# A change to a kernel

A Trainium2 kernel in raw Bass. Each change is traced through the code before it is run; then its result is given, and at the end why.

## The inputs

From the reference program:

~~~python
kernel_name = 'mk_conv_seq_d4_conv_nchw512_r2_d8dd5d'
~~~

The reference program's inputs, by name, type and shape:

~~~text
x: float32 [16, 256, 32, 32]
L0_conv_Wq: float32 [128, 256]
L0_conv_bq: float32 [128]
L0_conv_Wk: float32 [128, 256]
L0_conv_bk: float32 [128]
L0_conv_Wv: float32 [128, 256]
L0_conv_bv: float32 [128]
L0_conv_Wr: float32 [256, 128]
L0_conv_br: float32 [256]
L0_conv_gamma: float32 [256]
L0_conv_beta: float32 [256]
L0_conv_running_mean: float32 [256]
L0_conv_running_var: float32 [256]
L1_conv_gn_scale: float32 [256]
L1_conv_gn_bias: float32 [256]
L1_conv_w_qkv: float32 [768, 256]
L1_conv_b_qkv: float32 [768]
L1_conv_w_proj: float32 [256, 256]
L1_conv_b_proj: float32 [256]
L2_conv_norm1_w: float32 [256]
L2_conv_norm1_b: float32 [256]
L2_conv_kv_w: float32 [512, 256]
L2_conv_kv_b: float32 [512]
L2_conv_norm2_w: float32 [256]
L2_conv_norm2_b: float32 [256]
L2_conv_out_w: float32 [256, 256]
L2_conv_out_b: float32 [256]
L3_conv_bias: float32 [256]
L3_conv_up_filter: float32 [12]
L3_conv_down_filter: float32 [12]
~~~

## The kernel

This version passes the check below. Parts that the changes do not touch are left out, as marked.

~~~python
from contextlib import ExitStack
import concourse.bass as bass
from concourse import mybir
ALU = mybir.AluOpType
ACT = mybir.ActivationFunctionType
AX_X = mybir.AxisListType.X
F32 = mybir.dt.float32
F32R = mybir.dt.float32r
B, C, H, W = 16, 256, 32, 32
P = 128
CT = C // P
N = H * W
HALF = N // 2
NT = N // P
CR = C // 2
Q4 = 4
HEADS, DH = 8, 32
GROUPS4 = HEADS // Q4
UNITS = GROUPS4 * 2
# ... lines 20 to 35 stand in the diff
STEPS = UNITS * NT
SIDE = {
    0: ["q1"], 1: ["k1"], 3: ["proj0"], 4: ["proj1"], 5: ["stats2a"], 6: ["stats2b", "v1"], 7: ["norm2a"],
    8: ["norm2b", "copy_x"], 9: ["kv0"], 10: ["kv1"], 11: ["kv2"], 12: ["kv3"], 13: ["kmax0"], 14: ["kmax1"],
    15: ["kmaxT", "rmax0"], 16: ["spread", "rmax1"], 17: ["l0q", "qe0"], 18: ["l0k", "qe1"], 19: ["l0v", "ksub0"],
    20: ["corr0", "kexp0", "ksub1"], 21: ["corr1", "kexp1"], 22: ["corr2", "corr3", "qn"], 23: ["soft0"],
# ... lines 42 to 52 stand in the diff
def beside(n, i, j):
    for name in SIDE.get(n, ()):
        if name == "copy_x" or name.startswith(OF_B) or (i is not None and not name.startswith(OF_J)) \
                or (j is not None and name.startswith(OF_J)):
            yield name
START = 1
class Signal:
    def __init__(self, sem, per_image, size=1):
        self.sem, self.per_image, self.size = sem, per_image, size
    def __call__(self, image, k):
        image, away = image if isinstance(image, tuple) else (image, 0)
        return image * (self.per_image * self.size) + ((away * self.per_image + k) * self.size + START)
def number(image):
    return image[0] + image[1] if isinstance(image, tuple) else image
def chain_kernel(nc, x, weights, vectors, rows, filters, consts, out):
    with ExitStack() as ctx:
        def sb(name, shape, dt=F32, over=None):
            return (over or ctx).enter_context(nc.sbuf_tensor(name, shape, dt))
        looped = []
        def signal(name, per_image, size=1):
            made = Signal(ctx.enter_context(nc.semaphore(name)), per_image, size)
            if per_image:
                looped.append(made)
            return made
        ps = ctx.enter_context(nc.psum_tensor("ps", [P, 8, HALF], F32))
        wq0 = sb("wq0", [P, CT, 3 * CR])
        wr0 = sb("wr0", [P, C])
        wqk1 = sb("wqk1", [P, CT, 4 * P])
        wv1 = sb("wv1", [P, CT, C])
        wp1 = sb("wp1", [P, CT, C])
# ... lines 83 to 98 stand in the diff
        mv = sb("mv", [P, 3, CT, 2])
        sq = sb("sq", [P, 3, CT])
        gm = sb("gm", [P, 3, CT, 2])
# ... lines 102 to 109 left out
        xn1 = sb("xn1", [P, CT, N])
        ks = sb("ks", [P, HEADS, N], F32R)
        qs = sb("qs", [P, UNITS, Q4, HALF], F32R)
# ... lines 113 to 120 left out
        prob = sb("prob", [P, 2, Q4, HALF])
        recs = sb("recs", [P, HALF])
        att1 = sb("att1", [P, GROUPS4, N])
        with ExitStack() as own:
            hi1 = sb("hi1", [P, 2, N], F32R, over=own)
            lo1 = sb("lo1", [P, 2, N], F32R, over=own)
        qT0 = sb("qT0", [P, H, 32])
        kT0 = sb("kT0", [P, H, 32])
        vT0 = sb("vT0", [P, W, 32])
        mx0 = sb("mx0", [P, 32])
# ... lines 131 to 140 stand in the diff
        y0 = e0
        yc0 = qT0
        xn2 = sb("xn2", [P, CT, N])
        o3 = xn2
        rmx = sb("rmx", [P, NT])
        qsum = sb("qsum", [P, NT])
        qrec = sb("qrec", [P, NT])
# ... lines 148 to 160 stand in the diff
        def vv(name):
            at, n = VEC[name]
            return vec[:, at:at + n]
        def both(at=6):
            return ps[:, at:at + 2, :].rearrange("p a n -> p (a n)")
        def gn_ps(n):
            return ps[:, 7 if n == 2 else 6, 0:2 * CT].rearrange("p (c s) -> p c s", s=2)
        consts_in = signal("consts_in", 0)
# ... lines 169 to 214 left out
        xn2_ok = signal("xn2_ok", 2)
# ... lines 216 to 231 left out
        ctx_mm = signal("ctx_mm", CT)
        crec_ok = signal("crec_ok", CT)
        ctx_ok = signal("ctx_ok", CT)
# ... lines 235 to 254 stand in the diff
            first()
            period(0, None, 1)
            with eng.Fori(1, B - 1) as b:
# ... lines 258 to 260 left out
        def copied(eng, n, *images):
            if n % 4 or not isinstance(images[0], tuple):
# ... lines 263 to 266 left out
            return [(copy, away) for _, away in images]
# ... lines 268 to 271 left out
        block = ctx.enter_context(nc.Block())
        @block.sync
        def _(sp):
# ... lines 275 to 281 stand in the diff
            def copy_x(b, i, j):
                if i is not None:
                    sp.wait_ge(xn2_ok.sem, xn2_ok(i, 2))
                sp.dma_start(xa[:, :, :], xb[:, :, :]).then_inc(xa_in.sem, 16)
                if j is not None:
                    sp.wait_ge(xa_in.sem, xa_in(b, 1))
                    load(j)
            def stack(b, before, g, part):
                sp.wait_ge(hi1_ok.sem, hi1_ok(b, 2 * (2 * g + part + 1)))
                sp.wait_ge(lo1_ok.sem, lo1_ok(b, 2 * (2 * g + part + 1)))
                if before is not None:
                    sp.wait_ge(s_mm.sem, s_mm(before, STEPS * Q4 // 2 * (g + 1)))
                for h in range(Q4):
                    for r, of in enumerate(((hi1, lo1, hi1), (hi1, hi1, lo1))[part]):
                        at = slice(DH * r, DH * r + DH)
                        src = of[DH * h:DH * h + DH, part, :]
                        if part:
                            sp.dma_start(ks[at, g * Q4 + h, :].bitcast(F32), src.bitcast(F32))\
                              .then_inc(stack_ok[g].sem, 16)
                        else:
                            sp.dma_start(qs[at, 2 * g:2 * g + 2, h, :].bitcast(F32),
                                         src.bitcast(F32).rearrange("p (a n) -> p a n", a=2))\
                              .then_inc(stack_ok[g].sem, 16)
            def rows_in(b, u):
                sp.wait_ge(row_ok.sem, row_ok(b, 2 * u + 1))
                sp.dma_start(qs[STACK:STACK + 1, u % UNITS, :, :].bitcast(F32), mrow[:, :].bitcast(F32))\
                    .then_inc(row_in.sem, 16)
            def store(i, ct):
                sp.wait_ge(o3_ok.sem, o3_ok(i, ct + 1))
                sp.dma_start(out[number(i), ct * P:(ct + 1) * P, :], o3[:, ct, :]).then_inc(stored.sem, 16)
            def side(name, b, i, j):
                if name == "copy_x":
                    copy_x(b, i, j)
                elif name in ("q1", "k1"):
# ... lines 316 to 322 stand in the diff
                for name in FIRST:
                    side(name, None, None, 0)
                rows_in(0, 0)
            def period(b, i, j):
                for n in range(STEPS):
                    b, i, j = copied(sp, n, b, i, j)
# ... lines 329 to 338 left out
            periods(sp, first, period, last)
            sp.wait_ge(stored.sem, stored(B, 0))
        @block.gpsimd
        def _(pool):
# ... lines 343 to 348 left out
            pool.wait_ge(consts_in.sem, 16 * len(loads))
            pool.tensor_scalar(inv0[:, :], vv("var"), EPS, None, ALU.add).then_inc(prep_p.sem, 1)
# ... lines 351 to 372 left out
        def _(dve):
            dve.wait_ge(consts_in.sem, 16 * len(loads))
            dve.wait_ge(prep_p.sem, PREP_P)
            done = 0
            def prepared(ins):
# ... lines 378 to 391 stand in the diff
            prepared(dve.tensor_tensor(add0[:, :], vv("br"), vv("mean"), ALU.subtract))
            dve.wait_ge(prep_v.sem, done)
            prepared(dve.tensor_tensor(add0[:, :], add0[:, :], inv0[:, :], ALU.mult))
            dve.wait_ge(prep_v.sem, done)
            dve.tensor_tensor(add0[:, :], add0[:, :], vv("beta"), ALU.add).then_inc(prep_v.sem, 1)
            assert done + 1 == PREP_V + 1, done
            dve.wait_ge(prep_v.sem, done + 1)
            def stepper(n, i, k):
                def step(ins):
                    nonlocal k
                    k += 1
                    ins.then_inc(gn_v[n].sem, 1)
# ... lines 404 to 406 left out
            def stats(n, i, src, ct):
                step, last = stepper(n, i, ct)
                for half in range(2):
                    ins = dve.bn_stats(st6[:, n, ct, half, :], src[:, ct, half * HALF:(half + 1) * HALF])
                step(ins)
# ... lines 412 to 415 left out
                for ct in range(CT):
                    ins = dve.bn_aggr(mv[:, n, ct, :], st6[:, n, ct, :, :])
                step(ins)
                last()
                step(dve.tensor_tensor(sq[:, n, :], mv[:, n, :, 0], mv[:, n, :, 0], ALU.mult))
                last()
                step(dve.tensor_tensor(mv[:, n, :, 1], mv[:, n, :, 1], sq[:, n, :], ALU.add))
            def variances(n, i):
# ... lines 424 to 427 left out
                step(dve.tensor_tensor(gsq[:, n, :], gm[:, n, :, 0], gm[:, n, :, 0], ALU.mult))
                step(dve.tensor_scalar(gve[:, n, :], gm[:, n, :, 1], EPS, None, ALU.add))
                last()
                step(dve.tensor_tensor(gve[:, n, :], gve[:, n, :], gsq[:, n, :], ALU.subtract))
            def factors(n, i, scale, bias):
                step, last = stepper(n, i, 9)
                dve.wait_ge(gn_p[n].sem, gn_p[n](i, 1))
                step(dve.tensor_tensor(ga[:, n, :], rstd[:, n, :], vv(scale), ALU.mult))
                last()
                step(dve.tensor_tensor(gma[:, n, :], gm[:, n, :, 0], ga[:, n, :], ALU.mult))
# ... lines 438 to 440 left out
            def apply_norm(n, dst, src, ok):
                for ct in range(CT):
                    dve.tensor_scalar(dst[:, ct, :], src[:, ct, :], ga[:, n, ct:ct + 1], gb[:, n, ct:ct + 1],
                                      ALU.mult, ALU.add).then_inc(ok.sem, 1)
            def turn(j, m):
                dst, pattern = ((qT0, "p (h w) -> p h w"), (kT0, "p (h w) -> p h w"), (vT0, "p (h w) -> p w h"))[m]
                dve.wait_ge(l0_sb.sem, l0_sb(j, m + 1))
                dve.transpose(dst[:, :, :], slots0[:, m % 2, :].rearrange(pattern, h=H)).then_inc(tr0.sem, 1)
# ... lines 449 to 456 left out
            def weights0(j):
                dve.wait_ge(exp0.sem, exp0(j, 1))
                dve.transpose(pT0, e0).then_inc(pT0_ok.sem, 1)
                dve.tensor_reduce(sum0[:, :], e0, AX_X, ALU.add).then_inc(sum0_ok.sem, 1)
                dve.wait_ge(sum0_ok.sem, sum0_ok(j, 1))
                dve.reciprocal(sum0[:, :], sum0[:, :]).then_inc(sum0_ok.sem, 1)
            def result0(j):
                dve.wait_ge(sum0_ok.sem, sum0_ok(j, 2))
                dve.wait_ge(av0.sem, av0(j, 1))
                dve.tensor_tensor(y0, ps[:, 6:8, :].rearrange("p a (c n) -> p (a c) n", n=32),
                                  sum0[:, :].unsqueeze(2).to_broadcast([P, 32, 32]), ALU.mult).then_inc(y0_ok.sem, 1)
# ... lines 468 to 470 left out
            def residual0(j, ct):
                dve.wait_ge(wr_mm.sem, wr_mm(j, ct + 1))
                dve.scalar_tensor_tensor(out=xb[:, ct, :], in0=both(), scalar=inv0[:, ct:ct + 1], in1=xb[:, ct, :],
                                         op0=ALU.mult, op1=ALU.add).then_inc(res0.sem, 1)
                dve.wait_ge(res0.sem, res0(j, ct + 1))
                dve.tensor_scalar(xb[:, ct, :], xb[:, ct, :], add0[:, ct:ct + 1], None, ALU.add).then_inc(x1_ok.sem, 1)
            def low(b, g, part):
                k = 2 * g + part
                for hf in range(2):
                    at = slice(hf * HALF, (hf + 1) * HALF)
# ... lines 481 to 484 left out
            def values_in(b, g):
                dve.wait_ge(v1_mm.sem, v1_mm(b, g + 1))
                for m in range(2):
                    dve.tensor_tensor(vo[:, 4 * m:4 * m + 4, g * Q4:(g + 1) * Q4, 0:DH],
                                      ps[:, 6 + m, :].rearrange("p (s h d) -> p s h d", s=4, d=DH),
                                      rowc[:, g * P:(g + 1) * P].rearrange("p (s h d) -> p s h d", s=1, d=DH)
                                      .to_broadcast([P, 4, Q4, DH]), ALU.add).then_inc(v1_ok.sem, 1)
            def max_steps(b, m, pair):
                k = 4 * (2 * (m % 2) + pair) + m % NT // 2
                for e in range(2):
                    at = Q4 * m + 2 * pair + e
                    dve.wait_ge(max_mm.sem, max_mm(b, at + 1))
# ... lines 497 to 506 left out
            def sums_joined(b, t):
                dve.wait_ge(row_mm.sem, row_mm(b, t + 1))
                dve.wait_ge(apart_ok.sem, apart_ok(b, t + 1))
                dve.tensor_tensor(apart[:, :, :], apart[:, :, :], sumh[:, t % 2, :, :], ALU.mult).then_inc(rec_ok.sem, 1)
                dve.wait_ge(rec_ok.sem, rec_ok(b, 3 * t + 1))
                dve.tensor_tensor(rsum[:, :], apart[:, :, 0], apart[:, :, 1], ALU.add).then_inc(rec_ok.sem, 1)
# ... lines 513 to 523 left out
            def normalise(b, u):
# ... lines 525 to 527 left out
                dve.tensor_tensor(att1[:, g, th * HALF:(th + 1) * HALF], ps[:, 4, :], recs[:, :],
                                  ALU.mult).then_inc(att_ok.sem, 1)
            def residual1(i, ct):
                dve.wait_ge(proj_mm.sem, proj_mm(i, ct + 1))
                dve.wait_ge(xa_in.sem, xa_in(i, 1))
                dve.scalar_tensor_tensor(out=xa[:, ct, :], in0=both(), scalar=v("b_proj", ct), in1=xa[:, ct, :],
                                         op0=ALU.add, op1=ALU.add).then_inc(x2_ok.sem, 1)
            def kv_in(i, m):
                if m == 0:
                    dve.memset(v2[:, :, C:C + 1], 1.0).then_inc(ones2.sem, 1)
                for t in (2 * m, 2 * m + 1):
                    dve.wait_ge(kv_mm.sem, kv_mm(i, t + 1))
                    dve.tensor_tensor(k2[:, t, :], ps[:, 6 + t % 2, 0:C], rowc[:, C:2 * C], ALU.add).then_inc(kv_ok.sem, 1)
                    dve.tensor_tensor(v2[:, t, 0:C], ps[:, 6 + t % 2, C:2 * C], rowc[:, 2 * C:3 * C],
                                      ALU.add).then_inc(kv_ok.sem, 1)
# ... lines 543 to 549 left out
            def q_maxima(m):
                at = slice(4 * m, 4 * m + 4)
                dve.tensor_reduce(rmx[:, at], k2[:, at, :], AX_X, ALU.max, negate=True).then_inc(rmx_ok.sem, 1)
            def k_maxima_joined(i):
                dve.wait_ge(cmt_mm.sem, cmt_mm(i, 1))
                dve.tensor_reduce(cmc[:, :], ps[:, 6, 0:C].rearrange("p (a n) -> p a n", a=CT), AX_X, ALU.max)\
                    .then_inc(cmc_ok.sem, 1)
            def spread_in(i):
                dve.wait_ge(cmb_mm.sem, cmb_mm(i, 1))
                dve.tensor_copy(cmx[:, :], ps[:, 7, 0:C]).then_inc(cmb_ok.sem, 1)
            def k_less_max(i, m):
                at = slice(4 * m, 4 * m + 4)
                dve.wait_ge(cmb_ok.sem, cmb_ok(i, 1))
                dve.wait_ge(qe_ok.sem, qe_ok(i, 4 * m + 4))
                dve.tensor_tensor(k2[:, at, :], k2[:, at, :], cmx[:, :].unsqueeze(1).to_broadcast([P, 4, C]),
                                  ALU.subtract).then_inc(ksub.sem, 1)
            def q_normalise(i):
# ... lines 567 to 569 left out
                for t in range(NT):
                    dve.tensor_scalar(qe[:, t, :], qe[:, t, :], qrec[:, t:t + 1], float(C) ** -0.5,
                                      ALU.mult, ALU.mult).then_inc(qn_ok.sem, 1)
            def context_in(i, ct):
                dve.wait_ge(ctx_mm.sem, ctx_mm(i, ct + 1))
                dve.reciprocal(crec[:, ct:ct + 1], ps[:, 6 + ct, C:C + 1]).then_inc(crec_ok.sem, 1)
                dve.wait_ge(crec_ok.sem, crec_ok(i, ct + 1))
                dve.tensor_scalar(ctx2[:, ct, :], ps[:, 6 + ct, 0:C], crec[:, ct:ct + 1], None,
                                  ALU.mult).then_inc(ctx_ok.sem, 1)
            def q_turned(i, m):
# ... lines 580 to 594 stand in the diff
                    turn(j, "qkv".index(name[2]))
                elif name == "soft0":
                    less_max(j)
                elif name == "soft2":
# ... lines 599 to 601 left out
                elif name in ("wr0", "wr1"):
                    residual0(j, digit)
# ... lines 604 to 618 left out
                elif name == "v0":
# ... lines 620 to 622 left out
                elif name in ("proj0", "proj1"):
                    residual1(i, digit)
# ... lines 625 to 630 left out
                elif name == "norm2b":
                    factors(1, i, "gn2_scale", "gn2_bias")
                    dve.wait_ge(stored.sem, stored(i, 0))
                    apply_norm(1, xn2, xa, xn2_ok)
                elif name.startswith("kv"):
                    kv_in(i, digit)
                elif name in ("kmax0", "kmax1"):
                    k_maxima(i, b, digit)
                elif name in ("rmax0", "rmax1"):
                    q_maxima(digit)
# ... lines 641 to 644 left out
                elif name in ("ksub0", "ksub1"):
                    k_less_max(i, digit)
                elif name == "qn":
                    q_normalise(i)
                elif name in ("context0", "context1"):
                    context_in(i, digit)
                elif name in ("qT0", "qT1"):
                    q_turned(i, digit)
                elif name in ("stats3a", "stats3b"):
                    ct = "ab".index(name[-1])
                    dve.wait_ge(o2_ok.sem, o2_ok(i, ct + 1))
                    stats(2, i, o2, ct)
                elif name == "norm3a":
                    variances(2, i)
                elif name == "norm3b":
# ... lines 660 to 667 stand in the diff
                for m in range(NT):
                    max_steps(0, m, 0)
                    max_steps(0, m, 1)
# ... lines 671 to 707 left out
        def _(act):
            act.wait_ge(consts_in.sem, 16 * len(loads))
            act.wait_ge(prep_v.sem, PREP_V + 1)
# ... lines 711 to 720 left out
            def sums(b, m, pair):
                k = 4 * (2 * (m % 2) + pair) + m % NT // 2
                for e in range(2):
                    at = Q4 * m + 2 * pair + e
                    bank = MAX_BANKS[at % 3]
                    act.wait_ge(max_ok.sem, max_ok(b, at + 1))
                    act.activation(ps[:, bank, :], ps[:, bank, :], ACT.Exp, bias=mxh[:, k, e:e + 1],
# ... lines 728 to 731 left out
            def qkv0(j, b, m):
# ... lines 733 to 737 left out
                act.activation(slots0[:, m % 2, :], both(), ACT.Identity, bias=v(("bq", "bk", "bv")[m]))\
                    .then_inc(l0_sb.sem, 1)
            def high(b, g, part):
                k = 2 * g + part
                for hf in range(2):
# ... lines 743 to 745 left out
                    act.activation(hi1[:, part, hf * HALF:(hf + 1) * HALF], ps[:, 6 + hf, :], ACT.Identity,
                                   bias=v("b_qk", k)).then_inc(hi1_ok.sem, 1)
            def side(name, b, i, j):
                digit = int(name[-1]) if name[-1].isdigit() else None
# ... lines 750 to 758 left out
                elif name in ("qe0", "qe1"):
                    act.wait_ge(rmx_ok.sem, rmx_ok(i, digit + 1))
                    for t in range(4 * digit, 4 * digit + 4):
                        act.activation(qe[:, t, :], k2[:, t, :], ACT.Exp, bias=rmx[:, t:t + 1],
                                       accum_out=qsum[:, t:t + 1]).then_inc(qe_ok.sem, 1)
                elif name in ("kexp0", "kexp1"):
                    at = slice(4 * digit, 4 * digit + 4)
                    act.wait_ge(ksub.sem, ksub(i, digit + 1))
                    act.activation(k2[:, at, :], k2[:, at, :], ACT.Exp).then_inc(ke_ok.sem, 1)
                elif name in ("o20", "o21"):
                    act.wait_ge(o2_mm.sem, o2_mm(i, digit + 1))
                    act.activation(o2[:, digit, :], both(), ACT.Copy).then_inc(o2_ok.sem, 1)
                elif name == "gelu":
                    act.wait_ge(gn_v[2].sem, gn_v[2](i, 12))
# ... lines 773 to 787 stand in the diff
                for m in range(NT + LEAD):
                    sums(0, m, 0)
                    sums(0, m, 1)
# ... lines 791 to 814 left out
        def _(pe):
            pe.wait_ge(consts_in.sem, 16 * len(loads))
            pe.wait_ge(prep_p.sem, PREP_P)
            pe.wait_ge(prep_v.sem, PREP_V + 1)
            def product(dst, pairs):
                for n, (lhsT, rhs) in enumerate(pairs):
                    ins = pe.matmul(dst, lhsT, rhs, start=(n == 0), stop=(n == len(pairs) - 1))
                return ins
            def both_halves(weights, src, signal):
                for hf in range(2):
                    ins = product(ps[:, 6 + hf, :], [(w, s[:, hf * HALF:(hf + 1) * HALF]) for w, s in zip(weights, src)])
                ins.then_inc(signal.sem, 1)
            def channel_tiles(t):
                return [t[:, ct, :] for ct in range(CT)]
# ... lines 829 to 859 left out
            def turn(b, t, joined=True):
# ... lines 861 to 866 left out
                pe.transpose(ps[0:8 * Q4, spread_bank(t), 0:P], stat[:, :, :].rearrange("p a k -> p (a k)"),
                             ident[:, :]).then_inc(row_mm.sem, 1)
            def spread(b, t):
                pe.wait_ge(row_ok.sem, row_ok(b, 2 * t + 2))
                for a in range(4):
                    ins = pe.matmul(ps[:, spread_bank(t), a * P:(a + 1) * P], pick[:, a, :], srow[:, :],
                                    start=True, stop=True)
                ins.then_inc(spread_mm.sem, 1)
            def values(b, n, i=None):
# ... lines 876 to 881 left out
                for h in range(Q4):
                    ins = pe.matmul(ps[DH * h:DH * h + DH, 4, :], vo[:, s, (u // 2) * Q4 + h, :],
                                    prob[:, n % 2, h, :], start=(s == 0), stop=(s == NT - 1))
                ins.then_inc(av_mm.sem, 1)
# ... lines 886 to 897 left out
            def scores0(i, j, q):
# ... lines 899 to 902 left out
                for c in range(8 * q, 8 * q + 8):
                    for r in range(Q4):
                        at = slice(32 * r, 32 * r + 32)
                        ins = pe.matmul(ps[at, 6 + c // 16, 32 * (c % 16):32 * (c % 16) + 32],
                                        qT0[at, :, c], kT0[at, :, c], start=True, stop=True)
                if q == Q4 - 1:
                    ins.then_inc(corr0.sem, 1)
            def values0(i, j, q):
# ... lines 911 to 916 left out
                for c in range(8 * q, 8 * q + 8):
                    for r in range(Q4):
                        at = slice(32 * r, 32 * r + 32)
                        ins = pe.matmul(ps[at, 6 + c // 16, 32 * (c % 16):32 * (c % 16) + 32],
                                        pT0[at, c, :], vT0[at, :, c], start=True, stop=True)
                if q == Q4 - 1:
                    ins.then_inc(av0.sem, 1)
# ... lines 924 to 931 left out
            def qk1(b, i, g, part):
# ... lines 933 to 937 left out
                elif part == 0:
                    pe.wait_ge(v1_ok.sem, v1_ok(b, 2))
                    if i is not None:
                        pe.wait_ge(o3_ok.sem, o3_ok(i, 0))
                for hf in range(2):
# ... lines 943 to 946 left out
                    product(ps[:, 6 + hf, :], [(wqk1[:, kt, k * P:(k + 1) * P], xn1[:, kt, hf * HALF:(hf + 1) * HALF])
                                               for kt in range(CT)]).then_inc(qk1_mm.sem, 1)
            def v1(b, i, g):
                if g == 1 and i is not None:
                    pe.wait_ge(x2_ok.sem, x2_ok(i, 2))
                for t in range(NT):
                    if t % 4 == 0:
                        pe.wait_ge(lo1_ok.sem, lo1_ok(b, 2 * (2 * g + 1) + t // 4 + 1))
                    ins = product(ps[:, 6 + t // 4, (t % 4) * P:(t % 4 + 1) * P],
                                  [(xn1[:, kt, t * P:(t + 1) * P], wv1[:, kt, g * P:(g + 1) * P]) for kt in range(CT)])
                ins.then_inc(v1_mm.sem, 1)
            def proj(b, i, ct):
                if ct == 0:
                    if b is not None:
                        pe.wait_ge(lo1_ok.sem, lo1_ok(b, 8))
                    else:
                        pe.wait_ge(o3_ok.sem, o3_ok(i, 0))
# ... lines 964 to 966 left out
                both_halves([wp1[:, kt, ct * P:(ct + 1) * P] for kt in range(CT)], channel_tiles(att1), proj_mm)
            def kv(i, m):
                if m == 0:
                    pe.wait_ge(xn2_ok.sem, xn2_ok(i, 2))
                for t in (2 * m, 2 * m + 1):
                    if t >= 2:
                        pe.wait_ge(kv_ok.sem, kv_ok(i, 2 * (t - 1)))
                    product(ps[:, 6 + t % 2, :],
                            [(xn2[:, kt, t * P:(t + 1) * P], wkv2[:, kt, :]) for kt in range(CT)]).then_inc(kv_mm.sem, 1)
            def maxima_turned(i):
                pe.wait_ge(cmx_ok.sem, cmx_ok(i, CT))
                for ct in range(CT):
                    ins = pe.transpose(ps[:, 6, ct * P:(ct + 1) * P], cmx[:, ct * P:(ct + 1) * P], ident[:, :])
                ins.then_inc(cmt_mm.sem, 1)
            def maxima_spread(i):
                pe.wait_ge(cmc_ok.sem, cmc_ok(i, 1))
                for ct in range(CT):
                    ins = pe.matmul(ps[:, 7, ct * P:(ct + 1) * P], cmc[:, ct:ct + 1].to_broadcast([P, P]),
                                    ident[:, :], start=True, stop=True)
                ins.then_inc(cmb_mm.sem, 1)
            def context(i, j, ct):
# ... lines 988 to 991 left out
                product(ps[:, 6 + ct, 0:C + 1],
                        [(k2[:, t, ct * P:(ct + 1) * P], v2[:, t, :]) for t in range(NT)]).then_inc(ctx_mm.sem, 1)
            def q_turned(i, j, m):
# ... lines 995 to 1000 left out
                for hf in range(2):
                    if m == 1:
                        pe.wait_ge(qc_ok.sem, qc_ok(i, 1 + hf))
                    for t in range(4):
                        ins = pe.transpose(ps[:, 6 + hf, t * P:(t + 1) * P], qe[:, 4 * hf + t, m * P:(m + 1) * P],
                                           ident[:, :])
                    ins.then_inc(qt_mm.sem, 1)
            def o2_product(i, j, ct):
                if ct == 0:
                    pe.wait_ge(qc_ok.sem, qc_ok(i, 4))
                    if j is not None:
                        pe.wait_ge(res0.sem, res0(j, 2))
# ... lines 1013 to 1065 stand in the diff
                    qkv0(b, i, j, "qkv".index(name[2]))
                elif name.startswith("corr"):
                    scores0(i, j, digit)
                elif name.startswith("av"):
                    values0(i, j, digit)
                elif name in ("wr0", "wr1"):
                    wr(i, j, digit)
# ... lines 1073 to 1080 left out
                elif name == "v0":
# ... lines 1082 to 1084 left out
                elif name in ("proj0", "proj1"):
                    proj(b, i, digit)
# ... lines 1087 to 1094 left out
                elif name.startswith("kv"):
                    kv(i, digit)
# ... lines 1097 to 1100 left out
                elif name in ("context0", "context1"):
                    context(i, j, digit)
                elif name in ("qT0", "qT1"):
                    q_turned(i, j, digit)
                elif name in ("o20", "o21"):
# ... lines 1106 to 1115 stand in the diff
                for m in range(NT):
                    max_products(0, m, 0)
                    max_products(0, m, 1)
# ... lines 1119 to 1150 left out
def kernel(x, **w):
    import numpy as np
    import concourse.bacc as bacc
    from concourse.bass_utils import run_bass_kernel_spmd
    def tiles(a):
        a = np.asarray(a)
        return np.ascontiguousarray(a.reshape(-1, P, a.shape[-1]).transpose(1, 0, 2))
    def toeplitz(taps, index):
        padded = np.concatenate([np.asarray(taps)[::-1], np.zeros(1, np.float32)])
        return padded[np.where((index >= 0) & (index < TAPS), index, TAPS)]
    a = {k: np.asarray(v) for k, v in w.items()}
    x = np.asarray(x)
    L0, L1, L2, L3 = "L0_conv_", "L1_conv_", "L2_conv_", "L3_conv_"
    arrays = {"x": np.ascontiguousarray(x.reshape(B, C, N))}
    arrays["wq0"] = tiles(np.concatenate([a[L0 + "Wq"], a[L0 + "Wk"], a[L0 + "Wv"]]).T)
    arrays["wr0"] = np.ascontiguousarray(a[L0 + "Wr"].T)
    qkv = a[L1 + "w_qkv"].reshape(GROUPS4, Q4, 3, DH, C)
    arrays["wqk1"] = tiles(qkv[:, :, 0:2].transpose(0, 2, 1, 3, 4).reshape(4 * P, C).T)
    arrays["wv1"] = tiles(qkv[:, :, 2].reshape(C, C).T)
    arrays["wp1"] = tiles(a[L1 + "w_proj"].T)
    arrays["wkv2"] = tiles(a[L2 + "kv_w"].T)
    arrays["wo2"] = tiles(a[L2 + "out_w"].T)
    b_qkv = a[L1 + "b_qkv"].reshape(GROUPS4, Q4, 3, DH)
    vectors = {"bq": a[L0 + "bq"], "bk": a[L0 + "bk"], "bv": a[L0 + "bv"], "br": a[L0 + "br"],
               "gamma": a[L0 + "gamma"], "beta": a[L0 + "beta"], "mean": a[L0 + "running_mean"],
# ... lines 1176 to 1195 stand in the diff
        for t in range(4):
            arrays["pick"][1, h, t, t, h] = 1.0
    arrays["pick"] = arrays["pick"].reshape(8 * Q4, 4, P)
    for name, size in (("avg8", 8), ("avg16", 16)):
        arrays[name] = np.kron(np.eye(P // size), np.full((size, size), 1.0 / size)).astype(np.float32)
    nc = bacc.Bacc("TRN2", target_bir_lowering=False, num_devices=1)
    ap = {k: nc.dram_tensor("in_" + k, t.shape, mybir.dt.from_np(t.dtype), kind="ExternalInput").ap()
          for k, t in arrays.items()}
    out = nc.dram_tensor("out", (B, C, N), F32, kind="ExternalOutput").ap()
    chain_kernel(nc, ap["x"], ap, ap["vectors"], ap["rows"], ap, ap, out)
    got = run_bass_kernel_spmd(nc, [{"in_" + k: t for k, t in arrays.items()}], core_ids=[0])
    return got.results[0]["out"].reshape(B, C, H, W)
~~~

## The check

Each version is built for the chip and then run in the instruction-level simulator with its race detector on. The run must end, and the outputs must be finite and agree with the reference within bounds. A version can fail by a data race, a semaphore race, a deadlock, NaN or inf, wrong values, a read of memory that it has not written, or a refusal by the build. The simulator fills memory that was never written with NaN and refuses most reads of bytes that still belong to an earlier tile.

## Change 1, to the kernel above

~~~diff
--- before.py
+++ after.py
@@ -20,16 +20,13 @@
 STACK = 3 * DH
 EPS = 1e-5
 UPH = 2 * H
-UPT = UPH // 2
 TAPS = 12
-REACH = 3
-WIN = 2 * REACH + 1
 ROOT2 = float(2.0 ** 0.5)
 SLOPE = 0.2
 VEC = {}
 for _name, _n in (("bq", 1), ("bk", 1), ("bv", 1), ("br", CT), ("gamma", CT), ("beta", CT), ("mean", CT), ("var", CT),
                   ("gn1_scale", CT), ("gn1_bias", CT), ("b_qk", 2 * GROUPS4), ("b_proj", CT),
-                  ("gn2_scale", CT), ("gn2_bias", CT), ("gn3_scale", CT), ("gn3_bias", CT)):
+                  ("gn2_scale", CT), ("gn2_bias", CT), ("gn3_scale", CT), ("gn3_bias", CT), ("b_out", CT), ("b_fir", CT)):
     VEC[_name] = (sum(n for _, n in VEC.values()), _n)
 NVEC = sum(n for _, n in VEC.values())
 LEAD = 2
@@ -42,11 +39,11 @@
     24: ["soft1"], 25: ["context0"], 26: ["soft2", "context1"], 27: ["av0"], 28: ["av1"], 29: ["av2", "av3"],
     31: ["qT0"], 32: ["qT1"], 33: ["wr0"], 34: ["wr1"], 35: ["o20", "stats1a"], 36: ["o21", "stats1b"],
     37: ["norm1a", "stats3a"], 38: ["norm1b", "stats3b"], 39: ["q0"], 40: ["norm3a", "k0"], 41: ["norm3b"],
-    42: ["v0", "gelu"], 44: ["z0"], 45: ["z1"], 46: ["z2"], 47: ["z3"],
-    48: ["up0", "up1"], 49: ["up2", "up3"], 50: ["up4", "up5"], 51: ["up6", "up7"],
-    52: ["dn00"], 53: ["dn01"], 54: ["dn02"], 55: ["dn03"],
-    56: ["up8", "up9"], 57: ["up10", "up11"], 58: ["up12", "up13"], 59: ["up14", "up15"],
-    60: ["dn10"], 61: ["dn11"], 62: ["dn12"], 63: ["dn13"],
+    42: ["v0", "gelu"], 44: ["z0"], 45: ["z1"],
+    46: ["wu00"], 47: ["wu01"], 48: ["hu00"], 49: ["hu01"], 50: ["hu02"], 51: ["hu03"],
+    52: ["hd00"], 53: ["hd01"], 54: ["wd0"],
+    55: ["wu10"], 56: ["wu11"], 57: ["hu10"], 58: ["hu11"], 59: ["hu12"], 60: ["hu13"],
+    61: ["hd10"], 62: ["hd11"], 63: ["wd1"],
 }
 OF_B, OF_J = ("q1", "k1", "v1"), ("l0", "corr", "soft", "av", "wr", "stats1", "norm1", "q0", "k0", "v0")
 FIRST = [name for names in SIDE.values() for name in names if name.startswith(OF_J)]
@@ -83,16 +80,16 @@
         wkv2 = sb("wkv2", [P, CT, 2 * C])
         wo2 = sb("wo2", [P, CT, C])
         vec = sb("vec", [P, NVEC])
-        rowc = sb("rowc", [P, 5 * C])
+        rowc = sb("rowc", [P, 3 * C])
         ident = sb("ident", [P, P])
         avg8 = sb("avg8", [P, P])
         avg16 = sb("avg16", [P, P])
-        up_m = sb("up_m", [P, 4 * 3, P])
-        dn_m = sb("dn_m", [P, WIN * W])
+        up_m = sb("up_m", [P, P])
+        dn_m = sb("dn_m", [P, UPH])
         inv0 = sb("inv0", [P, CT])
         add0 = sb("add0", [P, CT])
         minus_half = sb("minus_half", [P, CT])
-        b_z = sb("b_z", [P, C])
+        b_z = sb("b_z", [P, CT])
         xb = sb("xb", [P, CT, N])
         xa = sb("xa", [P, CT, N])
         st6 = sb("st6", [P, 3, CT, 2, 6])
@@ -131,10 +128,6 @@
         sum0 = sb("sum0", [P, 32])
         cmx = sb("cmx", [P, C])
         ctx2 = sb("ctx2", [P, CT, C])
-        up_h = sb("up_h", [P, 4 * 3 * 2])
-        up_w = sb("up_w", [P, UPH])
-        dn_h = sb("dn_h", [P, WIN + 1])
-        dn_w = sb("dn_w", [P, W])
         sb("region_end", [P, 64])
         slots0 = xn1
         e0, pT0 = (slots0[:, m, :].rearrange("p (c n) -> p c n", n=32) for m in range(2))
@@ -148,13 +141,18 @@
         cmc = sb("cmc", [P, CT])
         crec = sb("crec", [P, CT])
         with ExitStack() as own:
-            up3 = sb("up3", [P, UPT, P], over=own)
+            u2 = sb("u2", [P, 2, 2, 2, HALF], over=own)
         k2 = sb("k2", [P, NT, C])
         qe = sb("qe", [P, NT, C])
-        v2 = sb("v2", [P, NT, C + 1])
+        with ExitStack() as own:
+            v2 = sb("v2", [P, NT, C + 1], over=own)
+        t1 = sb("t1", [P, CT, N])
+        sb("v2_end", [P, NT])
         qc = k2[:, :, :].rearrange("p t c -> p (t c)").rearrange("p (a n) -> p a n", a=CT)
         o2 = qe[:, :, :].rearrange("p t c -> p (t c)").rearrange("p (a n) -> p a n", a=CT)
-        z3 = v2[:, :, 0:C]
+        zs = qc
+        d1 = qc
+        u1 = o2
         def v(name, i=0):
             at = VEC[name][0]
             return vec[:, at + i:at + i + 1]
@@ -235,20 +233,24 @@
         o2_mm = signal("o2_mm", 2)
         o2_ok = signal("o2_ok", 2)
         g2_ok = signal("g2_ok", 2)
-        z_mm = signal("z_mm", 4)
-        z_ok = signal("z_ok", 4)
-        up_mm = signal("up_mm", UPT // 2)
-        relu_ok = signal("relu_ok", UPT // 2)
-        up_ok = signal("up_ok", UPT // 2)
-        dn_mm = signal("dn_mm", 2)
+        z_mm = signal("z_mm", CT)
+        zs_ok = signal("zs_ok", CT)
+        t1_ok = signal("t1_ok", CT)
+        wu_mm = signal("wu_mm", 4)
+        u1_ok = signal("u1_ok", 4)
+        hu_mm = signal("hu_mm", 8)
+        u2_ok = signal("u2_ok", 8)
+        hd_mm = signal("hd_mm", 4)
+        d1_ok = signal("d1_ok", 4)
+        wd_mm = signal("wd_mm", 2)
         o3_ok = signal("o3_ok", 2)
         stored = signal("stored", 2, 16)
         loads = [(wq0, weights["wq0"]), (wr0, weights["wr0"]), (wqk1, weights["wqk1"]), (wv1, weights["wv1"]),
                  (wp1, weights["wp1"]), (wkv2, weights["wkv2"]), (wo2, weights["wo2"]), (vec, vectors),
                  (rowc, rows), (ident, consts["ident"]), (avg8, consts["avg8"]), (avg16, consts["avg16"]),
                  (pick, consts["pick"]),
-                 (up_h, filters["up_h"]), (up_w, filters["up_w"]), (dn_h, filters["dn_h"]), (dn_w, filters["dn_w"])]
-        PREP_V = 27
+                 (up_m, filters["up_m"]), (dn_m, filters["dn_m"])]
+        PREP_V = 4
         PREP_P = 5
         MAX_BANKS = (2, 3, 5)
         def periods(eng, first, period, last):
@@ -275,7 +277,7 @@
             for made in looped:
                 sp.sem_inc(made.sem, START)
             for dst, src in loads:
-                sp.dma_start(dst[:, 0:WIN] if dst is dn_h else dst[tuple(slice(None) for _ in dst.shape)], src).then_inc(consts_in.sem, 16)
+                sp.dma_start(dst[tuple(slice(None) for _ in dst.shape)], src).then_inc(consts_in.sem, 16)
             def load(j):
                 for ct in range(CT):
                     sp.dma_start(xb[:, ct, :], x[number(j), ct * P:(ct + 1) * P, :]).then_inc(x_in.sem, 16)
@@ -316,7 +318,7 @@
                     stack(b, i, 1, int(name == "k1"))
                 elif name in ("q0", "k0"):
                     stack(j, b, 0, int(name == "k0"))
-                elif name in ("dn03", "dn13"):
+                elif name in ("wd0", "wd1"):
                     store(i, int(name[2]))
             def first():
                 load(0)
@@ -378,14 +380,9 @@
                 nonlocal done
                 done += 1
                 ins.then_inc(prep_v.sem, 1)
-            for m in range(4 * 3):
-                for e in range(2):
-                    prepared(dve.tensor_scalar(up_m[:, m, e * UPH:(e + 1) * UPH], up_w[:, :],
-                                               up_h[:, 2 * m + e:2 * m + e + 1], 4.0, ALU.mult, ALU.mult))
-            for r in range(WIN):
-                ins = dve.tensor_scalar(dn_m[:, r * W:(r + 1) * W], dn_w[:, :], dn_h[:, r:r + 1], None, ALU.mult)
-            prepared(ins)
-            dve.tensor_tensor(b_z[:, :], rowc[:, 3 * C:4 * C], rowc[:, 4 * C:5 * C], ALU.add)
+            prepared(dve.tensor_scalar(up_m[:, :], up_m[:, :], 2.0, None, ALU.mult))
+            prepared(dve.tensor_scalar(dn_m[:, :], dn_m[:, :], ROOT2 ** 0.5, None, ALU.mult))
+            dve.tensor_tensor(b_z[:, :], vv("b_out"), vv("b_fir"), ALU.add)
             dve.tensor_scalar(wqk1[:, :, :], wqk1[:, :, :], float(DH) ** -0.25, None, ALU.mult)
             dve.tensor_scalar(vv("b_qk"), vv("b_qk"), float(DH) ** -0.25, None, ALU.mult)
             dve.tensor_tensor(inv0[:, :], inv0[:, :], vv("gamma"), ALU.mult)
@@ -580,15 +577,25 @@
                 for hf in range(2):
                     dve.wait_ge(qt_mm.sem, qt_mm(i, 2 * m + hf + 1))
                     dve.tensor_copy(qc[:, m, hf * HALF:(hf + 1) * HALF], ps[:, 6 + hf, :]).then_inc(qc_ok.sem, 1)
-            def z_in(i, m):
-                dve.wait_ge(z_mm.sem, z_mm(i, m + 1))
-                dve.tensor_tensor(z3[:, 2 * m:2 * m + 2, :], ps[:, 6 + m % 2, :].rearrange("p (s c) -> p s c", s=2),
-                                  b_z[:, :].unsqueeze(1).to_broadcast([P, 2, C]), ALU.add).then_inc(z_ok.sem, 1)
-            def leaky(i, f):
-                dve.wait_ge(relu_ok.sem, relu_ok(i, f + 1))
-                tile = up3[:, 4 * (f % 8):4 * (f % 8) + 4, :].rearrange("p s c -> p (s c)")
-                dve.scalar_tensor_tensor(out=tile, in0=ps[:, 6 + f % 2, :], scalar=SLOPE * ROOT2, in1=tile,
-                                         op0=ALU.mult, op1=ALU.add).then_inc(up_ok.sem, 1)
+            def z_in(i, ct):
+                dve.wait_ge(z_mm.sem, z_mm(i, ct + 1))
+                dve.scalar_tensor_tensor(out=zs[:, ct, :], in0=both(), scalar=b_z[:, ct:ct + 1], in1=xn2[:, ct, :],
+                                         op0=ALU.add, op1=ALU.add).then_inc(zs_ok.sem, 1)
+                dve.wait_ge(zs_ok.sem, zs_ok(i, ct + 1))
+                dve.transpose(t1[:, ct, :].rearrange("p (h c) -> p h c", h=H),
+                              zs[:, ct, :].rearrange("p (h w) -> p h w", w=W)).then_inc(t1_ok.sem, 1)
+            def wide_turned(i, ct, half):
+                dve.wait_ge(wu_mm.sem, wu_mm(i, 2 * ct + half + 1))
+                dve.transpose(u1[:, half, :].rearrange("p (c w) -> p c w", w=W),
+                              both().rearrange("p (c h) -> p c h", h=H)).then_inc(u1_ok.sem, 1)
+            def short_turned(i, ct, half):
+                dve.wait_ge(hd_mm.sem, hd_mm(i, 2 * ct + half + 1))
+                dve.transpose(d1[:, half, :].rearrange("p (c h) -> p c h", h=H),
+                              both().rearrange("p (c w) -> p c w", w=W)).then_inc(d1_ok.sem, 1)
+            def result3(i, ct):
+                dve.wait_ge(wd_mm.sem, wd_mm(i, ct + 1))
+                dve.transpose(o3[:, ct, :].rearrange("p (h w) -> p h w", w=W),
+                              both().rearrange("p (h c) -> p h c", h=H)).then_inc(o3_ok.sem, 1)
             def side(name, b, i, j):
                 digit = int(name[-1]) if name[-1].isdigit() else None
                 if name in ("l0q", "l0k", "l0v"):
@@ -660,8 +667,12 @@
                     factors(2, i, "gn3_scale", "gn3_bias")
                 elif name.startswith("z"):
                     z_in(i, digit)
-                elif name.startswith("up"):
-                    leaky(i, int(name[2:]))
+                elif name.startswith("wu"):
+                    wide_turned(i, int(name[2]), digit)
+                elif name.startswith("hd"):
+                    short_turned(i, int(name[2]), digit)
+                elif name.startswith("wd"):
+                    result3(i, digit)
             def first():
                 for name in FIRST:
                     side(name, None, None, 0)
@@ -773,15 +784,11 @@
                     for ct in range(CT):
                         act.activation(o2[:, ct, :], o2[:, ct, :], ACT.Gelu, bias=gb[:, 2, ct:ct + 1],
                                        scale=ga[:, 2, ct:ct + 1]).then_inc(g2_ok.sem, 1)
-                elif name.startswith("up"):
-                    f = int(name[2:])
-                    act.wait_ge(up_mm.sem, up_mm(i, f + 1))
-                    act.activation(up3[:, 4 * (f % 8):4 * (f % 8) + 4, :].rearrange("p s c -> p (s c)"),
-                                   ps[:, 6 + f % 2, :], ACT.Relu, scale=(1.0 - SLOPE) * ROOT2).then_inc(relu_ok.sem, 1)
-                elif name in ("dn03", "dn13"):
-                    ct = int(name[2])
-                    act.wait_ge(dn_mm.sem, dn_mm(i, ct + 1))
-                    act.activation(o3[:, ct, :], both(), ACT.Copy).then_inc(o3_ok.sem, 1)
+                elif name.startswith("hu"):
+                    ct, q = int(name[2]), digit
+                    act.wait_ge(hu_mm.sem, hu_mm(i, 4 * ct + q + 1))
+                    act.activation(u2[:, q // 2, q % 2, :, :].rearrange("p a n -> p (a n)"), both(), ACT.Prelu,
+                                   alpha=SLOPE).then_inc(u2_ok.sem, 1)
             def first():
                 for name in FIRST:
                     side(name, None, None, 0)
@@ -1013,53 +1020,55 @@
                 else:
                     pe.wait_ge(o2_ok.sem, o2_ok(i, 1))
                 both_halves([ctx2[:, kt, ct * P:(ct + 1) * P] for kt in range(CT)], channel_tiles(qc), o2_mm)
-            def z_product(i, j, m):
-                if m == 0:
+            def z_product(i, j, ct):
+                if ct == 0:
                     pe.wait_ge(g2_ok.sem, g2_ok(i, 2))
                     if j is not None:
                         pe.wait_ge(v1_ok.sem, v1_ok(j, 2))
-                if m >= 2:
-                    pe.wait_ge(z_ok.sem, z_ok(i, m - 1))
-                for s in range(2):
-                    at = slice((2 * m + s) * P, (2 * m + s + 1) * P)
-                    for kt in range(CT):
-                        pe.matmul(ps[:, 6 + m % 2, s * C:(s + 1) * C], o2[:, kt, at], wo2[:, kt, :],
-                                  start=(kt == 0 and s == 0), stop=False, skip_group_check=True)
-                    for kt in range(CT):
-                        ins = pe.matmul(ps[:, 6 + m % 2, s * C + kt * P:s * C + (kt + 1) * P], xn2[:, kt, at],
-                                        ident[:, :], start=False, stop=True, skip_group_check=True)
-                ins.then_inc(z_mm.sem, 1)
-            def up(i, f):
-                ct = f // 8
-                if f == 0:
-                    pe.wait_ge(z_ok.sem, z_ok(i, 4))
-                elif f == 8:
+                else:
+                    pe.wait_ge(zs_ok.sem, zs_ok(i, 1))
+                both_halves([wo2[:, kt, ct * P:(ct + 1) * P] for kt in range(CT)], channel_tiles(o2), z_mm)
+            def wide(i, ct, half):
+                if half == 1:
+                    pe.wait_ge(u1_ok.sem, u1_ok(i, 2 * ct + 1))
+                elif ct == 1:
                     pe.wait_ge(o3_ok.sem, o3_ok(i, 1))
-                elif f != 1 and f != 9:
-                    pe.wait_ge(up_ok.sem, up_ok(i, f - 1))
-                for m in range(4):
-                    t = 4 * (f % 8) + m
-                    tiles = [(t // 4 + d, 3 * (t % 4) + d + 1) for d in (-1, 0, 1)
-                             if 0 <= t // 4 + d < NT and t - REACH < 4 * (t // 4 + d) + 4 and t + REACH >= 4 * (t // 4 + d)]
-                    ins = product(ps[:, 6 + f % 2, m * P:(m + 1) * P],
-                                  [(up_m[:, k, :], z3[:, s, ct * P:(ct + 1) * P]) for s, k in tiles])
-                ins.then_inc(up_mm.sem, 1)
-            def down(i, ct, part):
-                if part == 0:
-                    pe.wait_ge(up_ok.sem, up_ok(i, 8 * ct + 8))
-                for t in range(8 * part, 8 * part + 8):
-                    lo, hi = max(t - REACH, 0), min(t + REACH + 1, H)
-                    for bank in range(2):
-                        r, e = max(lo, 16 * bank), min(hi, 16 * bank + 16)
-                        if r >= e:
-                            continue
-                        at = (r - (t - REACH)) * W
-                        ins = pe.matmul(ps[:, 6 + bank, (r - 16 * bank) * W:(e - 16 * bank) * W],
-                                        up3[:, t, :], dn_m[:, at:at + (e - r) * W],
-                                        start=(t == (0, 16 - REACH)[bank]), stop=(t == (15 + REACH, UPT - 1)[bank]),
-                                        skip_group_check=True)
-                if part == 3:
-                    ins.then_inc(dn_mm.sem, 1)
+                else:
+                    pe.wait_ge(t1_ok.sem, t1_ok(i, CT))
+                for p in range(2):
+                    rows = slice(64 * p, 64 * p + 64)
+                    ins = pe.matmul(ps[:, 6 + p, :], up_m[rows, :],
+                                    t1[rows, ct, :].rearrange("p (h c) -> p c h", h=H)[:, 16 * half:16 * half + 16, :],
+                                    start=True, stop=True)
+                ins.then_inc(wu_mm.sem, 1)
+            def tall(i, ct, q):
+                if q == 0:
+                    pe.wait_ge(u1_ok.sem, u1_ok(i, 2 * ct + 2))
+                else:
+                    pe.wait_ge(u2_ok.sem, u2_ok(i, 4 * ct + q))
+                for g in range(2):
+                    rows = slice(64 * g, 64 * g + 64)
+                    ins = pe.matmul(ps[:, 6 + g, :], up_m[rows, :], u1[rows, q // 2, (q % 2) * HALF:(q % 2 + 1) * HALF],
+                                    start=True, stop=True)
+                ins.then_inc(hu_mm.sem, 1)
+            def short(i, ct, half):
+                if half == 0:
+                    pe.wait_ge(u2_ok.sem, u2_ok(i, 4 * ct + 4))
+                else:
+                    pe.wait_ge(d1_ok.sem, d1_ok(i, 2 * ct + 1))
+                for p in range(2):
+                    for g in range(2):
+                        ins = pe.matmul(ps[64 * g:64 * g + 64, 6 + p, :], dn_m[:, :], u2[:, half, p, g, :],
+                                        start=True, stop=True)
+                ins.then_inc(hd_mm.sem, 1)
+            def narrow(i, ct):
+                pe.wait_ge(d1_ok.sem, d1_ok(i, 2 * ct + 2))
+                for hh in range(2):
+                    for p in range(2):
+                        ins = pe.matmul(ps[64 * p:64 * p + 64, 6 + hh, :], dn_m[:, :],
+                                        d1[:, :, p * HALF:(p + 1) * HALF].rearrange("q a (c h) -> q h a c", h=H)[:, 16 * hh:16 * hh + 16, :, :],
+                                        start=True, stop=True)
+                ins.then_inc(wd_mm.sem, 1)
             def side(name, b, i, j):
                 digit = int(name[-1]) if name[-1].isdigit() else None
                 if name in ("l0q", "l0k", "l0v"):
@@ -1106,10 +1115,14 @@
                     o2_product(i, j, digit)
                 elif name.startswith("z"):
                     z_product(i, j, digit)
-                elif name.startswith("up"):
-                    up(i, int(name[2:]))
-                elif name.startswith("dn"):
-                    down(i, int(name[2]), digit)
+                elif name.startswith("wu"):
+                    wide(i, int(name[2]), digit)
+                elif name.startswith("hu"):
+                    tall(i, int(name[2]), digit)
+                elif name.startswith("hd"):
+                    short(i, int(name[2]), digit)
+                elif name.startswith("wd"):
+                    narrow(i, digit)
             def first():
                 for name in FIRST:
                     side(name, None, None, 0)
@@ -1176,20 +1189,19 @@
                "var": a[L0 + "running_var"], "gn1_scale": a[L1 + "gn_scale"], "gn1_bias": a[L1 + "gn_bias"],
                "b_qk": b_qkv[:, :, 0:2].transpose(0, 2, 1, 3).reshape(-1), "b_proj": a[L1 + "b_proj"],
                "gn2_scale": a[L2 + "norm1_w"], "gn2_bias": a[L2 + "norm1_b"],
-               "gn3_scale": a[L2 + "norm2_w"], "gn3_bias": a[L2 + "norm2_b"]}
+               "gn3_scale": a[L2 + "norm2_w"], "gn3_bias": a[L2 + "norm2_b"],
+               "b_out": a[L2 + "out_b"], "b_fir": a[L3 + "bias"]}
     arrays["vectors"] = np.ascontiguousarray(np.concatenate([vectors[k].reshape(-1, P) for k in VEC]).T)
-    row = np.concatenate([b_qkv[:, :, 2].reshape(-1), a[L2 + "kv_b"], a[L2 + "out_b"], a[L3 + "bias"]])
+    row = np.concatenate([b_qkv[:, :, 2].reshape(-1), a[L2 + "kv_b"]])
     arrays["rows"] = np.ascontiguousarray(np.broadcast_to(row, (P, row.size)))
-    lane = np.arange(P)
-    h4, w4 = lane // W, lane % W
-    r, d, e = (i.reshape(-1) for i in np.meshgrid(np.arange(4), np.arange(-1, 2), np.arange(2), indexing="ij"))
-    up = a[L3 + "up_filter"]
-    arrays["up_h"] = toeplitz(up, 2 * (4 * d[None] + h4[:, None]) - (2 * r + e)[None] + 6)
-    arrays["up_w"] = toeplitz(up, 2 * w4[:, None] - np.arange(UPH)[None] + 6)
-    down = a[L3 + "down_filter"]
-    e2, w2 = lane // UPH, lane % UPH
-    arrays["dn_h"] = toeplitz(down, e2[:, None] - 2 * np.arange(WIN)[None] + 11)
-    arrays["dn_w"] = toeplitz(down, w2[:, None] - 2 * np.arange(W)[None] + 5)
+    wide = toeplitz(a[L3 + "up_filter"], 2 * np.arange(W)[:, None] - np.arange(UPH)[None] + 6)
+    arrays["up_m"] = np.zeros((2, 2, W, 2, UPH), np.float32)
+    arrays["up_m"][:, 0, :, 0] = arrays["up_m"][:, 1, :, 1] = wide
+    arrays["up_m"] = arrays["up_m"].reshape(P, P)
+    arrays["dn_m"] = np.zeros((2, UPH, 2, W), np.float32)
+    narrow = toeplitz(a[L3 + "down_filter"], np.arange(UPH)[:, None] - 2 * np.arange(W)[None] + 5)
+    arrays["dn_m"][0, :, 0] = arrays["dn_m"][1, :, 1] = narrow
+    arrays["dn_m"] = arrays["dn_m"].reshape(P, UPH)
     arrays["ident"] = np.eye(P, dtype=np.float32)
     arrays["pick"] = np.zeros((2, Q4, 4, 4, Q4, DH), np.float32)
     for h in range(Q4):
~~~

### Trace

1. The hunks in order.
 - Constants: UPT, REACH and WIN go; VEC gains `b_out` and `b_fir`. SIDE gets names z0-1, wu, hu, hd, wd at entries 44 to 63.
 - SBUF: `rowc` is 3C, `up_m` [P,128], `dn_m` [P,64], `b_z` [P,2].
 - `up_h`, `up_w`, `dn_h`, `dn_w` are deleted between `ctx2` and `region_end`.
 - `up3` becomes `u2`; `v2` moves into `own` with `t1` and `v2_end` after it. Aliases are `zs = d1 = qc` and `u1 = o2`.
 - Signals: z_mm, zs_ok, t1_ok, wu_mm, u1_ok, hu_mm, u2_ok, hd_mm, d1_ok, wd_mm. PREP_V = 4; loads change.
 - SP: the store now follows wd0 and wd1.
 - DVE: preparation, `z_in`, three transposing stages. ACT: Prelu into `u2`. PE: `z_product`, `wide`, `tall`, `short`, `narrow` on banks 6 and 7.
 - Host: filter matrices and vectors.

2. Preparation count. `prepared` runs for up_m (1), dn_m (2), the add0 subtract (3) and the multiply (4). `assert done + 1 == PREP_V + 1` gives 5 == 5. PE and ACT wait for 5, the last DVE increment. up_m and dn_m come by DMA under `consts_in`, which DVE awaits first. This closes.

3. Increments per image. `z_mm`: `both_halves` increments once per ct, 2. wu: 2 ct × 2 halves = 4. hu: 2 × 4 = 8. hd: 4. wd: 2, and o3_ok: 2 from `result3`. Each matches its declaration. `wide` for ct 1, half 1 is awaited as `2 * ct + half + 1` = 4, the last value of that image.

4. Banks 6 and 7. Does PE overwrite them before a reader is done? z1 waits zs_ok 1; wu00 waits t1_ok 2; wu01 waits u1_ok 1; hu00 waits u1_ok 2; hu0q waits u2_ok q; hd00 waits u2_ok 4; hd01 waits d1_ok 1; wd0 waits d1_ok 2; wu10 waits o3_ok 1. Every one follows the evacuation of the previous product. Each wait is met by a side entry listed earlier, so no cycle shows.

5. `u2` against `u1` and `d1`. `u2` has 4096 words and is freed before `k2` (2048) and `qe` (2048), so u2[:,0] is k2 and u2[:,1] is qe. Does ACT destroy u1 too early? q = 2 writes qe words 0-1023, which is u1[:,0], read by q = 0 and 1. q = 3 writes u1[:,1] after `hu_mm` of q = 3. `act.wait_ge(hu_mm.sem, hu_mm(i, 4 * ct + q + 1))` closes it. d1[:,half] writes k2's halves after `hd_mm`; `short(.., 0)` has then read all of u2[:,0]. This closes.

6. `t1` and `v2`. v2 holds 8 × 257 = 2056 words; t1 2048 plus v2_end 8 is 2056, so later addresses stay. The ones column is rewritten by `dve.memset(v2[:, :, C:C + 1], 1.0)` per image, after DVE awaited every `wu_mm`. This closes.

7. Does the other overlay, `hi1`/`lo1`, keep its size? hi1 is 2 × 1024 = 2048 words per partition and lo1 the same: 4096 words, freed when `own` ends. Over them, before the change: qT0, kT0, vT0 3 × 1024 = 3072; mx0 32; sum0 32; cmx 256; ctx2 512; up_h 24; up_w 64; dn_h 8; dn_w 32; region_end 64. The total is 4096 exactly. All these sizes are multiples of 32 bytes.

8. After the change the four filter tensors (24 + 64 + 8 + 32 = 128 words) are gone and `sb("region_end", [P, 64])` is unchanged. The total is 3968. The next allocation, `xn2 = sb("xn2", [P, CT, N])`, therefore starts 128 words (512 bytes) inside the old region. Thus xn2[:, 0, 0:128] is lo1[:, 1, 896:1024], and o3 is the same buffer.

9. Are these live together? lo1 part 1 is written by `low` for k1 (entry 1, image b) and k0 (entry 40, image j). xn2 of image i is written at norm2b (entry 8), read by `kv` at 9 to 12 and by the new `z_in` at 44 and 45; o3 is written at 54 and 63 and stored by DMA. So k0 at 40 falls inside the life of xn2.

10. Run period b = 1, i = 0, j = 2. At entry 1 `low` writes lo1[:,1,:], and SP issues `stack(b, i, 1, 1)`, whose source `of[DH * h:DH * h + DH, part, :]` with `of = lo1` at r = 2 reads words 896-1023. These DMAs signal `stack_ok[1]`. At entry 8 DVE's norm2b writes xn2[:,0,:]. Its printed waits are gn_p inside `factors` and `dve.wait_ge(stored.sem, stored(i, 0))`. Neither follows from `stack_ok[1]`; `stored` concerns earlier output DMAs. PE's wait on stack_ok stands in left-out lines. Group 1 is units 2 and 3, and nothing printed brings that wait ahead of norm2b. The DMA read and the DVE write of the same bytes are unordered.

11. A second pair: the `sp.dma_start(out[...], o3[:, ct, :])` for ct = 0 reads those bytes, and the next period's `low` at entry 1 writes them. The wait on `stored` comes only at norm2b, entry 8, so the printed code does not order that pair either. The Trainium skill's DMA page says the completion semaphore is the order a kernel author has; an early issue is no substitute.

12. Values also break. At entry 40 DVE puts lo1 of image 2 into xn2[:,0,0:128] of image 0, and at 44 `in1=xn2[:, ct, :]` adds it to z. DVE program order makes this certain: unless the simulator refuses that read first, finite wrong outputs follow in channel tile 0, the first 128 positions.

13. The remaining places. Prelu with `alpha` is an ACT operand; the two dn_m scalings of 2^(1/4) multiply to √2, and the two of 2.0 to 4. `short` writes partitions 64g to 64g+63 with 64 stationary columns, aligned to the column tiles. None gives an earlier fault.

14. Weighing. The wrong values come only at 44, where the simulator may refuse the read, and are otherwise compared at the end of the run. The unordered DMA reads of lo1 against DVE's xn2 write are met in the first period with an image i, by the race detector during the run. The left-out waits could order one pair, but two independent pairs stand open. The forecast is a data race caused by the shrunken overlay, with wrong values behind it.

Verdict before the run: it fails with a data race (chance of passing: 4 in 100).

### Result

The version failed with a data race.

~~~text
RaceCondition: Single-core race (core 0)
WRITE(xn2) without proper synchronization with prior op READ(lo1) that updates stack_ok1 to 625, but this WRITE only waited on stack_ok1 >= 385. The prior op is SDMA packets on HWDGE queue of SP (qSPDynamicHW) engines 0,1,2,3,4,5,6,7,8,9,10,11,12,13,14,15 (#111 on engine 0).
Prior Instruction I-293 :  SP DMACopy out=[dt.float32@ks_set+528384:[[8192, 32], [1, 1024]]] in=[dt.float32@lo1_set+1024:[[2048, 32], [1, 1024]]] queue=qSPDynamicHW mode=Copy oob_is_err=True cce_op=AluOpType.bypass single_packet=False ant_dge_precooked=False  update:S[stack_ok1]+=16
Current Instruction I-1361 : DVE TensorScalarPtr wait:S[stored]>=R[DVE_tmp_1358] out=[dt.float32@xn2_set:[[2048, 128], [1, 1024]]] in=[dt.float32@xa_set:[[2048, 128], [1, 1024]], dt.float32@ga_set+2:[[6, 128], [1, 1]], dt.float32@gb_set+2:[[6, 128], [1, 1]]] op0=AluOpType.mult reverse0=False op1=AluOpType.add reverse1=False apply_transpose=False is_tensor_scalar_addr=False is_scalar_tensor_tensor=False is_tensor_tensor_scan=False negate_second_output=False  update:S[xn2_ok]++1
~~~

## Trying a fix

Steps 8 and 10 found this. With START 1 and 24 DMAs of 16 per image, 385 completes image 0, and 625 = 385 + 15 × 16 is image 1's DMA of k1 with h = 0, r = 2, reading `lo1`. `region_end` must regain 128 words.

~~~diff
--- before.py
+++ after.py
@@ -129,5 +129,5 @@
         cmx = sb("cmx", [P, C])
         ctx2 = sb("ctx2", [P, CT, C])
-        sb("region_end", [P, 64])
+        sb("region_end", [P, 192])
         slots0 = xn1
         e0, pT0 = (slots0[:, m, :].rearrange("p (c n) -> p c n", n=32) for m in range(2))
~~~

The tensors from `qT0` to `region_end` sum to 3968 + 128 = 4096 words again, so `xn2` and `o3` begin after `lo1`, which removes the reported DMA race and the overwritten values. No semaphore changes, and the kernel before the change held the same 4096 words there. The remaining risk is a second fault in the new resampling stages, which image 0 had not reached at its norm2b; steps 3 to 6 leave them counted and ordered. Chance of passing: 91 in 100.

The patched version stopped with an error in the simulator.

~~~text
NotImplementedError: the simulator doesn't model ACTIVATE function Prelu
~~~

### A second try, on top of the first

The first cause was right: its race is gone, and the run now reaches a second fault that it hid. The message gives no semaphore and no address; it refuses the ACTIVATE function Prelu. The only printed use is the ACT branch for hu00 to hu13, where the change replaced a Relu and a DVE combination by `ACT.Prelu` with `alpha=SLOPE`. A repair must supply the same leaky function from modelled operations. With slope 0.2, 0.8 × relu(x) + 0.2 × x gives x above zero and 0.2 × x below. ACT can write the first term into `u2`, and DVE can add the second from PSUM. DVE must follow ACT through a new `relu_ok`, while `u2_ok` must move to DVE so that PE keeps both banks and `u2` until the sum is done.

~~~diff
--- before.py
+++ after.py
@@ -240,4 +240,5 @@
         u1_ok = signal("u1_ok", 4)
         hu_mm = signal("hu_mm", 8)
+        relu_ok = signal("relu_ok", 8)
         u2_ok = signal("u2_ok", 8)
         hd_mm = signal("hd_mm", 4)
@@ -589,4 +590,9 @@
                 dve.transpose(u1[:, half, :].rearrange("p (c w) -> p c w", w=W),
                               both().rearrange("p (c h) -> p c h", h=H)).then_inc(u1_ok.sem, 1)
+            def leaky(i, ct, q):
+                dve.wait_ge(relu_ok.sem, relu_ok(i, 4 * ct + q + 1))
+                tile = u2[:, q // 2, q % 2, :, :].rearrange("p a n -> p (a n)")
+                dve.scalar_tensor_tensor(out=tile, in0=both(), scalar=SLOPE, in1=tile,
+                                         op0=ALU.mult, op1=ALU.add).then_inc(u2_ok.sem, 1)
             def short_turned(i, ct, half):
                 dve.wait_ge(hd_mm.sem, hd_mm(i, 2 * ct + half + 1))
@@ -670,4 +676,6 @@
                 elif name.startswith("wu"):
                     wide_turned(i, int(name[2]), digit)
+                elif name.startswith("hu"):
+                    leaky(i, int(name[2]), digit)
                 elif name.startswith("hd"):
                     short_turned(i, int(name[2]), digit)
@@ -788,6 +796,6 @@
                     ct, q = int(name[2]), digit
                     act.wait_ge(hu_mm.sem, hu_mm(i, 4 * ct + q + 1))
-                    act.activation(u2[:, q // 2, q % 2, :, :].rearrange("p a n -> p (a n)"), both(), ACT.Prelu,
-                                   alpha=SLOPE).then_inc(u2_ok.sem, 1)
+                    act.activation(u2[:, q // 2, q % 2, :, :].rearrange("p a n -> p (a n)"), both(), ACT.Relu,
+                                   scale=1.0 - SLOPE).then_inc(relu_ok.sem, 1)
             def first():
                 for name in FIRST:
~~~

Relu with a scale and the DVE sum both stood in the passing kernel. `relu_ok` and `u2_ok` each count 2 × 4 = 8 per image; PE's waits on `u2_ok` now follow both readers of banks 6 and 7. DVE meets each hu entry between wu and hd, so no wait points forward. Only one input is in PSUM. One more semaphore and the matrices and transposes behind this stage, not yet run through, are the remaining risks. Chance of passing: 88 in 100.

The patched version passed the check.

The last run confirms that the race, the refused `Prelu` and any fault after them are gone; the patched version was not run on a chip. The enlarged `region_end` cures the overlap, as the first try's run shows alone. The other hunks passed only together. They give up the change's single ACT step per `hu` entry for a Relu, a DVE sum and a handoff through `relu_ok`. No other printed line needs mending.

## Why change 1 failed

A tensor laid over a freed region is safe against the old tenant only where their bytes are apart, or where the last use of one is ordered before the first write of the other. Before the change the overlay summed to exactly 4096 words, and that sum alone kept `xn2` past `lo1`. The need for a wait comes from the message and, for DMA completion, from the Trainium skill's DMA page: the completion semaphore is the order that a kernel author has.

The second fault has its own rule, from the second message: a function that the simulator does not model ends the run, whatever its operands. That is a limit of the check and says nothing of `Prelu` on a chip. The second try only works round that limit; the enlarged `region_end` is what cures the race.

The overlap would harm a chip too: at k0 `low` likely overwrites `xn2` words (its store line is left out) that `z_in` later adds. This is not run.

The trace in hindsight. The forecast was right, by the real cause. Steps 7 and 8 decided it: 4096 against 3968 recounts correctly. Step 10 named the reported pair, the `lo1` r = 2 stack read against the norm2b write in period b = 1.

One clause is false, and it did not carry the verdict: step 12 limits the wrong outputs to the first 128 positions. Those are rows 0 to 3 of `zs`, and the 12-tap height filters in `tall` and `short` would spread the damage to further rows.

Step 10 rested partly on PE lines left out; the message's 385 confirms that no such wait came early enough. Step 11's output-store pair and step 12's overwrite at k0 are not settled by the result; both need the overlap, so the patched version has neither.

Step 13 closed `Prelu` as an operand question and did not ask whether the check can run it. The first try's run shows that it cannot. The race came earlier and hid this, so the verdict stands.

To carry over. When a change deletes tensors that were allocated over a freed region, add up the region in words again: if the total falls below the size of the freed region, the next buffer begins on bytes that the old tenant may still use.
